# Transformer network: causal attention, mixture of experts, hyperbolic attention, feed-forward

A Trainium2 kernel in Tile, and a series of changes to it. Each change is traced through the code, then its result is given.

The 8192 tokens are held in SBUF as 16 groups of 512, the tiles `xg`, and every block adds its result into them. In `causal_attention` a step loop walks 128 units, one per group, head group and sequence: step n computes the queries of two heads of unit n + 2's head group and the scores of unit n, transposes the weights of unit n - 1, and multiplies each finished pair of units by the values in `mix`. The PSUM tags `pj`, `s`, `pT` and `av` have 2, 3, 2 and 1 slots of one bank each, which is all eight banks. The PE does the matmuls and transposes, VectorE and ScalarE empty PSUM, and pieces of other work are spread over the steps through the lists `at` and `pieces`. Data dependencies between tiles yield the semaphores, and `tc.manual_schedule` keeps the loop's PE instructions in code order.

## The inputs

The reference program's inputs, by name, type and shape:

~~~text
L0_attn_x: float32 [32, 256, 128]
L0_attn_Wkqv: float32 [16, 128, 264]
L0_attn_bkqv: float32 [16, 264]
L0_attn_Wp: float32 [128, 128]
L0_attn_bp: float32 [128]
L0_ffn_gate_w: float32 [16, 128]
L0_ffn_e_bias: float32 [16]
L0_ffn_gate_proj: float32 [16, 64, 128]
L0_ffn_up_proj: float32 [16, 64, 128]
L0_ffn_down_proj: float32 [16, 128, 64]
L0_ffn_shared_gate_w: float32 [64, 128]
L0_ffn_shared_up_w: float32 [64, 128]
L0_ffn_shared_down_w: float32 [128, 64]
L1_attn_wq: float32 [128, 128]
L1_attn_wk: float32 [128, 128]
L1_attn_wv: float32 [128, 128]
L1_attn_wo: float32 [128, 128]
L1_ffn_w1: float32 [128, 512]
L1_ffn_b1: float32 [512]
L1_ffn_w2: float32 [512, 128]
L1_ffn_b2: float32 [128]
~~~

## The kernel

This version passes the check below. Parts that the changes do not touch are left out, as marked.

~~~python
import math
from contextlib import ExitStack
import concourse.bass as bass
import concourse.tile as tile
from concourse import mybir
from concourse._compat import with_exitstack
from concourse.masks import make_identity
F32 = mybir.dt.float32
BF16 = mybir.dt.bfloat16
AF = mybir.ActivationFunctionType
ALU = mybir.AluOpType
AX = mybir.AxisListType
PSUM = bass.MemoryType.PSUM
P = 128
B, N, D = 32, 256, 128
T = B * N
TG = 4
GT = TG * P
NG = T // GT
QUAD = 4
EPS = 1e-5
H = 16
DH = D // H
ROWS = 32
HG = P // ROWS
NHG = H // HG
NE, INTER = 16, 64
NPG = 4
TOP_K, TOPK_GROUP, SCALING = 4, 2, 2.5
WIDTH = 512
MASKED = -1e30
NEAREST, FARTHEST = 1.01, 1e10
class Net:
    def __init__(self, ctx, tc, w, out):
        self.tc, self.nc, self.w, self.out = tc, tc.nc, w, out
        nc = self.nc
        self.const = const = ctx.enter_context(tc.tile_pool(name="const", bufs=1))
        self.ident = const.tile([P, P], F32, name="ident")
        make_identity(nc, self.ident)
        self.eps = const.tile([P, 1], F32, name="eps")
# ... lines 41 to 43 left out
        for g in range(NG):
            t = const.tile([P, TG, D], F32, name=f"x{g}")
            eng = nc.sync if g % 2 == 0 else nc.gpsimd
            eng.dma_start(out=t, in_=x[g * GT : (g + 1) * GT, :].rearrange("(t p) d -> p t d", p=P))
            self.xg.append(t)
    def load(self, pool, name, eng=None):
        src = self.w[name]
        t = pool.tile(list(src.shape), F32, name=f"w_{name}")
        (eng or self.nc.scalar).dma_start(out=t, in_=src)
        return t
    def load_row(self, pool, name):
        src = self.w[name]
        t = pool.tile([P, src.shape[1]], F32, name=f"w_{name}")
        self.nc.scalar.dma_start(out=t, in_=src[0, :].partition_broadcast(P))
        return t
    def stats(self, pool, quad):
        nc = self.nc
        n = QUAD * TG
        mv = pool.tile([P, n, 2], F32, tag="mv", name=f"mv{quad}")
        for i in range(n):
            st = pool.tile([P, nc.vector.BN_STATS_DIM], F32, tag="st", bufs=4, name=f"st{quad}_{i}")
            nc.vector.bn_stats(st, self.xg[quad * QUAD + i // TG][:, i % TG, :])
            nc.vector.bn_aggr(mv[:, i, :], st)
        rstd = pool.tile([P, n], F32, tag="rstd", name=f"rstd{quad}")
# ... lines 68 to 70 left out
    def normed(self, pool, psum, tag, g, mv, rstd, bufs=2):
        nc = self.nc
        xn = pool.tile([P, TG, D], F32, tag="xn", bufs=2, name=f"xn{g}")
# ... lines 74 to 78 left out
        ps = psum.tile([P, GT], F32, tag=tag, name=f"xnT_ps{g}")
        for t in range(TG):
            nc.tensor.transpose(ps[:, t * P : (t + 1) * P], xn[:, t, :], self.ident)
        xT = pool.tile([P, GT], F32, tag="xT", bufs=bufs, name=f"xT{g}")
        nc.scalar.copy(xT, ps)
        return xT
    def add_transposed(self, pool, psum, tag, g, yT):
        nc = self.nc
        ps = psum.tile([P, TG, D], F32, tag=tag, name=f"y_ps{g}")
        for t in range(TG):
            nc.tensor.transpose(ps[:, t, :], yT[:, t * P : (t + 1) * P], self.ident)
        nc.vector.tensor_add(self.xg[g], ps, self.xg[g])
    def value_tiles(self, pool, n):
        nc = self.nc
        tiles = []
        for i in range(2):
            va = pool.tile([P, n, H, ROWS], F32, name=f"va{i}")
            nc.gpsimd.memset(va, 0.0)
            nc.gpsimd.memset(va[:, :, :, DH : DH + 1], 1.0)
            tiles.append(va)
        return tiles
    def causal_attention(self, prep):
        nc, tc = self.nc, self.tc
        scale = 1.0 / math.sqrt(D)
        with (
            tc.tile_pool(name="a0w", bufs=1) as wp,
            tc.tile_pool(name="a0", bufs=2) as pool,
            tc.tile_pool(name="a0ps", bufs=2, space=PSUM) as psum,
        ):
            w_v = wp.tile([P, D], F32, name="w_v")
            m_all = wp.tile([P, H, D], F32, name="m_all")
            m_bias = wp.tile([P, H], F32, name="m_bias")
            c_w = wp.tile([P, H], F32, name="c_w")
            c_0 = wp.tile([P, H], F32, name="c_0")
            bv, bp = self.load_row(wp, "bv"), self.load_row(wp, "bp")
            ones = wp.tile([P, P], F32, name="ones")
            nc.gpsimd.memset(ones, 1.0)
            mask = wp.tile([P, N], F32, name="mask")
# ... lines 117 to 124 left out
            for i in range(2):
                half = [
                    pool.tile([P, HG, N], F32, tag=t, bufs=3, name=f"{n}{i}").rearrange("p h (l d) -> p (h l) d", l=2)
                    for t, n in (("p1", "wq"), ("pa", "wk"))
                ]
                for h in range(0, H // 2, HG):
                    for x, n, eng in zip(half, ("wq", "wk"), (nc.scalar, nc.sync)):
                        o = i * H // 2 + h
                        eng.dma_start(out=x[:, h : h + HG], in_=self.w[n][:, o : o + HG])
                halves.append(half)
            bk, bq = self.load(wp, "bk"), self.load(wp, "bq")
            nc.scalar.dma_start(out=w_v, in_=self.w["wv"])
            vecs = psum.tile([P, 3, H], F32, tag="pj", name="vecs")
            for h in range(0, H, HG):
                wq, wk = (x[:, h % (H // 2) : h % (H // 2) + HG] for x in halves[h // (H // 2)])
                ps = psum.tile([P, HG, D], F32, tag="s", bufs=3, name=f"m_ps{h}")
                for j in range(HG):
                    nc.tensor.matmul(ps[:, j], wq[:, j], wk[:, j], start=True, stop=True)
                nc.scalar.copy(m_all[:, h : h + HG], ps)
            for h in range(H):
                wq, wk = (x[:, h % (H // 2)] for x in halves[h // (H // 2)])
                nc.tensor.matmul(vecs[:, 0, h : h + 1], wk, bq[:, h : h + 1], start=True, stop=True)
                nc.tensor.matmul(vecs[:, 1, h : h + 1], wq, bk[:, h : h + 1], start=True, stop=True)
            bb = wp.tile([P, H], F32, name="bb")
            nc.vector.tensor_mul(bb, bq, bk)
            nc.tensor.matmul(vecs[:, 2], ones, bb, start=True, stop=True)
            nc.vector.tensor_copy(m_bias, vecs[:, 0])
            nc.vector.tensor_copy(c_w, vecs[:, 1])
            nc.vector.tensor_copy(c_0, vecs[:, 2])
            stat = {}
            def statistics(g):
                q = g // QUAD
                if q not in stat:
                    stat[q] = [
                        pool.tile([P, QUAD * TG] + x, F32, tag=n, name=f"{n}{q}") for n, x in (("mv", [2]), ("rstd", []))
                    ]
                for t in range(TG):
                    st = pool.tile([P, nc.vector.BN_STATS_DIM], F32, tag="st", bufs=4, name=f"st{g}_{t}")
                    nc.vector.bn_stats(st, self.xg[g][:, t, :])
                    nc.vector.bn_aggr(stat[q][0][:, (g % QUAD) * TG + t, :], st)
            def deviations(q):
                mv, rstd = stat[q]
                nc.scalar.activation(rstd, mv[:, :, 1], AF.Sqrt, bias=self.eps)
                nc.vector.reciprocal(rstd, rstd)
            def normed(g):
                mv, rstd = stat[g // QUAD]
                xn = pool.tile([P, TG, D], F32, tag="xn", bufs=2, name=f"xn{g}")
# ... lines 172 to 179 left out
                oT = pool.tile([P, NHG, GT], F32, tag="oT", name=f"oT{g}")
                groups[g] = {"g": g, "xn": xn, "va": vas[g % 2], "oT": oT}
            def tokens(g):
                ps = psum.tile([P, GT], F32, tag="pj", name=f"xnT_ps{g}")
                for t in range(TG):
                    nc.tensor.transpose(ps[:, t * P : (t + 1) * P], groups[g]["xn"][:, t, :], self.ident)
                xT = groups[g]["xT"] = pool.tile([P, GT], F32, tag="xT", name=f"xT{g}")
                nc.scalar.copy(xT, ps)
            def values(g):
                G = groups[g]
                v_ps = psum.tile([P, TG, D], F32, tag="pj", name=f"v_ps{g}")
                for t in range(TG):
                    nc.tensor.matmul(v_ps[:, t, :], G["xT"][:, t * P : (t + 1) * P], w_v, start=True, stop=True)
                nc.vector.tensor_add(
                    G["va"][:, :, :, 0:DH],
                    v_ps.rearrange("p t (h d) -> p t h d", h=H),
                    bv.rearrange("p (h d) -> p h d", h=H).unsqueeze(1).to_broadcast([P, TG, H, DH]),
                )
            def constants(g):
                G = groups[g]
                c_ps = psum.tile([P, TG, H], F32, tag="pj", name=f"c_ps{g}")
                for t in range(TG):
                    nc.tensor.matmul(c_ps[:, t, :], G["xT"][:, t * P : (t + 1) * P], c_w, start=True, stop=True)
                cs = G["cs"] = pool.tile([P, TG, H], F32, tag="cs", name=f"cs{g}")
                nc.vector.tensor_add(cs, c_ps, c_0.unsqueeze(1).to_broadcast([P, TG, H]))
                nc.vector.tensor_scalar(cs, cs, scale, None, ALU.mult)
            def queries(G, hg, js):
                if js[0] == 0:
                    tTs[G["g"], hg] = pool.tile([P, HG, GT], F32, tag="tT", bufs=3, name=f"tT{G['g']}_{hg}")
                for j in js:
                    h = hg * HG + j
                    ps = psum.tile([P, GT], F32, tag="pj", name=f"t_ps{G['g']}_{h}")
                    nc.tensor.matmul(ps, m_all[:, h], G["xT"], start=True, stop=True)
                    nc.scalar.activation(tTs[G["g"], hg][:, j], ps, AF.Identity, bias=m_bias[:, h : h + 1])
            def scores(G, hg, i, tT, between):
# ... lines 215 to 218 left out
                lo = pool.tile([P, 2, HG], F32, tag="lo", bufs=3, name=f"lo_{name}")
                p0 = pool.tile([P, HG, P], F32, tag="p0", bufs=3, name=f"p0_{name}")
                p1 = pool.tile([P, HG, N], F32, tag="p1", bufs=3, name=f"p1_{name}")
                def masked(out, x, m, accum):
                    nc.vector.tensor_tensor_reduce(
                        out=out, in0=x, in1=m, scale=-scale, scalar=3e38, op0=ALU.add, op1=ALU.min, accum_out=accum
                    )
                s0 = psum.tile([P, HG, P], F32, tag="s", bufs=3, name=f"s0_{name}")
                for j in range(HG):
                    nc.tensor.matmul(s0[:, j], tT[:, j, o : o + P], xT[:, o : o + P], start=True, stop=True)
                for j in range(HG):
                    masked(p0[:, j], s0[:, j], mask[:, P:], lo[:, 0, j : j + 1])
                between[0]()
                for j in range(0, HG, 2):
                    s = psum.tile([P, 2, N], F32, tag="s", bufs=3, name=f"s1_{name}_{j}")
                    for l in range(2):
                        nc.tensor.matmul(
                            s[:, l], tT[:, j + l, o + P : o + N], xT[:, o : o + N], start=True, stop=True
                        )
                    for l in range(2):
                        masked(p1[:, j + l], s[:, l], mask, lo[:, 1, j + l : j + l + 1])
                    between[1 + j // 2]()
                cs = G["cs"][:, 2 * i : 2 * i + 2, hs]
                nc.vector.tensor_sub(lo, lo, cs)
                nc.vector.tensor_add(lo, lo, cs)
                for j in range(0, HG, 2):
                    for p, c in ((p0, 0), (p1, 1)):
                        for l in (j, j + 1):
                            nc.scalar.activation(
                                p[:, l], p[:, l], AF.Exp, bias=lo[:, c, l : l + 1], scale=-1.0
                            )
                return p0, p1
            def turn(name, p0, p1):
                pa = pool.tile([P, HG, N], F32, tag="pa", bufs=3, name=f"pa_{name}")
                pb = pool.tile([P, HG, P], F32, tag="pb", bufs=3, name=f"pb_{name}")
                def first(j, copy):
                    ps = psum.tile([P, 2, N], F32, tag="pT", name=f"pa_ps_{name}_{j}")
                    for l in range(2):
                        nc.tensor.transpose(ps[:, l, 0:P], p0[:, j + l], self.ident)
                        nc.tensor.transpose(ps[:, l, P:], p1[:, j + l, 0:P], self.ident)
                    copy(pa[:, j : j + 2], ps)
                def second():
                    ps = psum.tile([P, HG, P], F32, tag="pT", name=f"pb_ps_{name}")
                    for j in range(HG):
                        nc.tensor.transpose(ps[:, j], p1[:, j, P:], self.ident)
                    nc.vector.tensor_copy(pb, ps)
                return (pa, pb), (lambda: first(0, nc.vector.tensor_copy), lambda: first(2, nc.scalar.copy), second)
            def mix(pair):
                G, hg = pair[0][:2]
                av = psum.tile([P, 2, N], F32, tag="av", bufs=1, name=f"av{G['g']}_{hg}")
                va = G["va"]
                for _, _, i, pa, pb in pair:
                    for k in range(2):
                        for j in range(HG):
                            nc.tensor.matmul(
                                av[j * ROWS : (j + 1) * ROWS, i, k * P :], va[:, 2 * i + k, hg * HG + j, :],
                                pb[:, j] if k else pa[:, j], start=k == 0, stop=k == 1,
                            )
                nc.scalar.copy(G["oT"][:, hg], av.rearrange("p i n -> p (i n)"))
            def divided(G, i):
                g, oT = G["g"], G["oT"]
                sa = G["sa", i] = pool.tile([P, 2, H, DH], F32, tag="sa", name=f"sa{g}_{i}")
                for k in range(2):
                    o_ps = psum.tile([P, H, ROWS], F32, tag="pj", name=f"o_ps{g}_{i}_{k}")
                    for hg in range(NHG):
                        nc.tensor.transpose(
                            o_ps[:, hg * HG : (hg + 1) * HG, :].rearrange("p h r -> p (h r)"),
                            oT[:, hg, (2 * i + k) * P : (2 * i + k + 1) * P],
                            self.ident,
                        )
                    rs = pool.tile([P, H, 1], F32, tag="rs", name=f"rs{g}_{i}_{k}")
                    nc.vector.reciprocal(rs, o_ps[:, :, DH : DH + 1])
                    nc.vector.tensor_mul(sa[:, k], o_ps[:, :, 0:DH], rs.to_broadcast([P, H, DH]))
            def turned_back(G):
                sT_ps = psum.tile([P, GT], F32, tag="pj", name=f"sT_ps{G['g']}")
                for i in range(2):
                    for k in range(2):
                        nc.tensor.transpose(
                            sT_ps[:, (2 * i + k) * P : (2 * i + k + 1) * P],
                            G["sa", i][:, k].rearrange("p h d -> p (h d)"), self.ident,
                        )
                sT = G["sT"] = pool.tile([P, GT], F32, tag="sT", bufs=1, name=f"sT{G['g']}")
                nc.scalar.copy(sT, sT_ps)
            def projected(G):
                pr = psum.tile([P, TG, D], F32, tag="pj", name=f"pr{G['g']}")
                for t in range(TG):
                    nc.tensor.matmul(pr[:, t, :], G["sT"][:, t * P : (t + 1) * P], w_p, start=True, stop=True)
                x = self.xg[G["g"]]
                nc.vector.tensor_add(x, pr, x)
            units = [(g, hg, i) for g in range(NG) for hg in range(NHG) for i in range(2)]
            per = NHG * 2
            last = len(units)
            groups, tTs, pieces, pair = {}, {}, [], []
            at = [[] for _ in range(last + 2)]
            for g in range(1, NG):
                for f, n in ((normed, 7), (tokens, 6), (values, 4), (constants, 2)):
                    at[g * per - n].append(lambda f=f, g=g: f(g))
            for g in range(QUAD, NG):
                at[g // QUAD * QUAD * per - 12 + g % QUAD].append(lambda g=g: statistics(g))
            for q in range(1, NG // QUAD):
                at[q * QUAD * per - 8].append(lambda q=q: deviations(q))
            for g in range(NG - 1):
                n = (g + 1) * per
                at[n + 2].append(lambda g=g: divided(groups[g], 0))
                at[n + 4].append(lambda g=g: divided(groups[g], 1))
                at[n + 6].append(lambda g=g: turned_back(groups[g]))
                at[n + 8].append(lambda g=g: projected(groups[g]))
                if (g + 1) % QUAD == 0:
                    at[n + 8].append(lambda g=g: pieces.extend(self.preparation(g // QUAD, prep, psum, "pj")))
            def step(n, scored):
                later = units[n + 2] if n + 2 < last else None
                if later:
                    queries(groups[later[0]], later[1], (2 * later[2], 2 * later[2] + 1))
                half, between = None, (lambda: None,) * 3
                if scored:
                    G, hg, i, p0, p1 = scored
                    turned, between = turn(f"{G['g']}_{hg}_{i}", p0, p1)
                    half = (G, hg, i, *turned)
                new = None
                if n < last:
                    g, hg, i = units[n]
                    new = (groups[g], hg, i, *scores(groups[g], hg, i, tTs[g, hg], between))
                else:
                    for f in between:
                        f()
                if len(pair) == 2:
                    mix(pair)
                    pair.clear()
                if half:
                    pair.append(half)
                for f in at[n]:
                    f()
                if pieces:
                    pieces.pop(0)()
                return new
# ... lines 354 to 358 left out
            for js in ((0, 1), (2, 3)):
                queries(groups[0], 0, js)
            values(0)
            constants(0)
            scored = None
            with tc.manual_schedule(engines={mybir.EngineType.PE}):
                for n in range(last + 2):
                    scored = step(n, scored)
            G = groups[NG - 1]
            for i in range(2):
                divided(G, i)
            turned_back(G)
            projected(G)
    def routing_tiles(self, keep, dram):
        nc = self.nc
        ng = NE // NPG
        self.gate_w, self.e_bias = self.load(keep, "gate_w", nc.gpsimd), self.load_row(keep, "e_bias")
        self.before = {}
        for m in (NE, ng):
            self.before[m] = keep.tile([P, m, m], F32, name=f"before{m}")
            nc.gpsimd.memset(self.before[m], 1.0)
            nc.gpsimd.affine_select(
                out=self.before[m], in_=self.before[m], pattern=[[1, m], [-1, m]], compare_op=ALU.is_gt,
                fill=0.0, base=0, channel_multiplier=0,
            )
        self.xt = [dram.tile([P, GT], F32, name=f"xt{g}") for g in range(NG)]
        self.rows = [dram.tile([NE, GT], F32, name=f"rows{g}") for g in range(NG)]
    def expert_weights(self, keep):
        eng = self.nc.gpsimd
        self.w_e = {n: self.load(keep, n, eng) for n in ("w_g", "w_u", "w_d", "s_g", "s_u", "s_d")}
    def preparation(self, quad, pool, psum, tag):
        nc = self.nc
        n = QUAD * TG
        ng = NE // NPG
        groups = range(quad * QUAD, (quad + 1) * QUAD)
        def tile_of(name, shape):
            return pool.tile(shape, F32, tag=name, name=f"{name}{quad}")
# ... lines 396 to 398 left out
        def statistics(g):
            for t in range(TG):
                st = pool.tile([P, nc.vector.BN_STATS_DIM], F32, tag="rst", bufs=2, name=f"rst{g}_{t}")
                nc.vector.bn_stats(st, self.xg[g][:, t, :])
                nc.vector.bn_aggr(mv[:, (g % QUAD) * TG + t, :], st)
        def deviations():
            nc.scalar.activation(rstd, mv[:, :, 1], AF.Sqrt, bias=self.eps)
            nc.vector.reciprocal(rstd, rstd)
        parts = {}
        def normed(g):
            xn = parts["xn"] = pool.tile([P, TG, D], F32, tag="rxn", name=f"rxn{g}")
            for t in range(TG):
                i = (g % QUAD) * TG + t
                nc.gpsimd.tensor_scalar(
                    xn[:, t, :], self.xg[g][:, t, :], mv[:, i, 0:1], rstd[:, i : i + 1], ALU.subtract, ALU.mult
                )
        def tokens(g):
            ps = psum.tile([P, GT], F32, tag=tag, name=f"rxT_ps{g}")
            for t in range(TG):
                nc.tensor.transpose(ps[:, t * P : (t + 1) * P], parts["xn"][:, t, :], self.ident)
            xT = parts["xT"] = pool.tile([P, GT], F32, tag="rxT", name=f"rxT{g}")
            nc.scalar.copy(xT, ps)
            nc.sync.dma_start(out=self.xt[g], in_=xT)
        def scored(g):
            xT = parts["xT"]
            logits = psum.tile([P, TG, NE], F32, tag=tag, name=f"logits{g}")
            for t in range(TG):
                nc.tensor.matmul(
                    logits[:, t, :], xT[:, t * P : (t + 1) * P], self.gate_w, start=True, stop=True
                )
            part = slice((g % QUAD) * TG, (g % QUAD + 1) * TG)
            nc.scalar.activation(s[:, part], logits, AF.Tanh, scale=0.5)
        def compare(part, x, m, out, name):
# ... lines 432 to 434 left out
            gt = pool.tile([P, k, m, m], F32, tag=f"gt{m}", name=f"gt{name}")
            nc.vector.tensor_tensor(gt, b, a, ALU.is_gt)
            eq = pool.tile([P, k, m, m], F32, tag=f"eq{m}", name=f"eq{name}")
# ... lines 438 to 461 left out
        def weights(g):
            part = slice((g % QUAD) * TG, (g % QUAD + 1) * TG)
            rank = pool.tile([P, n, NE], F32, tag="rank", name=f"rank{g}")
# ... lines 465 to 467 left out
            tot = pool.tile([P, TG, 1], F32, tag="tot", name=f"tot{g}")
# ... lines 469 to 472 left out
        def turned(g):
            ps = psum.tile([NE, GT], F32, tag=tag, name=f"wT_ps{g}")
            for t in range(TG):
                nc.tensor.transpose(ps[:, t * P : (t + 1) * P], wt[:, (g % QUAD) * TG + t, :], self.ident)
            wT = pool.tile([NE, GT], F32, tag="wT", name=f"wT{g}")
            nc.scalar.copy(wT, ps)
            nc.sync.dma_start(out=self.rows[g], in_=wT)
        def each(f):
            return [lambda g=g: f(g) for g in groups]
        return [
            *each(statistics), deviations,
            *(lambda f=f, g=g: f(g) for g in groups for f in (normed, tokens, scored)), best_groups,
            *(lambda f=f, g=g: f(g) for g in groups for f in (weights, turned)),
        ]
    def survey_tiles(self, keep, dram):
        self.w_qkv, self.w_o = self.load(keep, "w_qkv", self.nc.sync), self.load(keep, "w_o", self.nc.sync)
        self.xc = [dram.tile([P, GT], F32, name=f"xc{g}") for g in range(NG)]
        self.rv = keep.tile([P, NG, TG], F32, name="rv")
        self.ra = keep.tile([P, NG, TG, 2, H], F32, name="ra")
        self.ends = keep.tile([P, 2, NG], F32, name="ends")
        self.flag = keep.tile([1, 1], mybir.dt.int32, name="flag")
    def survey(self, pool, psum, g):
        nc = self.nc
        mv = pool.tile([P, TG, 2], F32, tag="smv", name=f"smv{g}")
        xn = pool.tile([P, TG, D], F32, tag="sxn", bufs=1, name=f"sxn{g}")
        for t in range(TG):
            st = pool.tile([P, nc.vector.BN_STATS_DIM], F32, tag="sst", bufs=4, name=f"sst{g}_{t}")
# ... lines 500 to 505 left out
        ps = psum.tile([P, GT], F32, tag="w", name=f"xc_ps{g}")
        for t in range(TG):
            nc.tensor.transpose(ps[:, t * P : (t + 1) * P], xn[:, t, :], self.ident)
        xc = pool.tile([P, GT], F32, tag="sxc", name=f"sxc{g}")
        nc.scalar.copy(xc, ps)
        nc.sync.dma_start(out=self.xc[g], in_=xc)
        n2 = pool.tile([P, TG, 2 * H], F32, tag="sn2", name=f"sn2_{g}")
        for i in range(2):
            qk = psum.tile([P, 2, 2 * D], F32, tag="w", name=f"sqk{g}_{i}")
            for t in range(2):
                nc.tensor.matmul(
                    qk[:, t], xc[:, (2 * i + t) * P : (2 * i + t + 1) * P], self.w_qkv[:, 0 : 2 * D],
                    start=True, stop=True,
                )
            sq = pool.tile([P, 2, 2 * D], F32, tag="ssq", bufs=1, name=f"ssq{g}_{i}")
# ... lines 521 to 530 left out
    def survey_result(self, pool, psum):
        nc = self.nc
        least = pool.tile([P, 1], F32, tag="least", name="least")
        most = pool.tile([P, 1], F32, tag="most", name="most")
# ... lines 535 to 539 left out
        ps = psum.tile([1, P], F32, tag="w", name="flag_ps")
        nc.tensor.transpose(ps, least, self.ident)
        nc.vector.tensor_reduce(self.flag, ps, AX.X, ALU.min)
    def experts(self, prep):
        nc, tc = self.nc, self.tc
        NCH = NE * INTER // P
        w_g, w_u, w_d, s_g, s_u, s_d = (self.w_e[n] for n in ("w_g", "w_u", "w_d", "s_g", "s_u", "s_d"))
        with (
            tc.tile_pool(name="mo", bufs=2) as pool,
            tc.tile_pool(name="mops", bufs=2, space=PSUM) as psum,
        ):
            def fetched(g):
                xT = pool.tile([P, GT], F32, tag="xT", bufs=3, name=f"bxT{g}")
                nc.sync.dma_start(out=xT, in_=self.xt[g])
                wb = pool.tile([P, NCH, GT], F32, tag="wb", bufs=3, name=f"wb{g}")
# ... lines 555 to 561 left out
                return xT, wb
            pieces = self.preparation(NG // QUAD - 1, prep, psum, "w")
            ready = fetched(0)
            for g in range(NG):
                xT, wb = ready
                y_ps = psum.tile([P, GT], F32, tag="y", name=f"y_ps{g}")
                for c in range(NCH + 1):
                    if c == 1 and g + 1 < NG:
                        ready = fetched(g + 1)
                    shared = c == NCH
# ... lines 572 to 575 left out
                    g_ps = psum.tile([P, GT], F32, tag="g", name=f"g_ps{g}_{c}")
                    nc.tensor.matmul(g_ps[:m, :], wg, xT, start=True, stop=True)
                    u_ps = psum.tile([P, GT], F32, tag="u", name=f"u_ps{g}_{c}")
                    nc.tensor.matmul(u_ps[:m, :], wu, xT, start=True, stop=True)
                    act = pool.tile([P, GT], F32, tag="act", bufs=3, name=f"act{g}_{c}")
                    nc.scalar.activation(act[:m, :], g_ps[:m, :], AF.Silu)
# ... lines 582 to 587 left out
                yT = pool.tile([P, GT], F32, tag="yT", name=f"yT{g}")
# ... lines 589 to 592 left out
    def queue_after(self, ins, last):
        if last is not None:
            self.tc.add_manual_dep(
                ins.ins, last.ins.name,
                mybir.DependencyInfo(mybir.DependencyClass.NoSync, mybir.DependencyReason.DATA),
                reason="order of the activation tables",
            )
        return ins
    def hyperbolic_attention(self):
        nc, tc = self.nc, self.tc
        PART = 10
        USED = 14
        FAR = float(2**24)
        LIMIT = 3.5e5
        with (
            tc.tile_pool(name="a1w", bufs=1) as wp,
            tc.tile_pool(name="a1", bufs=2) as pool,
            tc.tile_pool(name="a1ps", bufs=2, space=PSUM) as psum,
        ):
# ... lines 612 to 614 left out
            for i in range(3):
                va = wp.tile([P, 2, H, ROWS], F32, name=f"va{i}")
                nc.gpsimd.memset(va, 0.0)
                nc.gpsimd.memset(va[:, :, :, DH : DH + 1], 1.0)
                vas.append(va)
            qa = wp.tile([P, 2, H, ROWS], F32, name="qa")
            nc.gpsimd.memset(qa, 0.0)
            nc.gpsimd.memset(qa[:, :, :, 9:10], 2.0)
            ka = wp.tile([P, 2, H, ROWS], F32, name="ka")
            nc.gpsimd.memset(ka, 0.0)
            nc.gpsimd.memset(ka[:, :, :, 8:9], 2.0)
            only_b = wp.tile([P, 1], F32, name="only_b")
            only_a = wp.tile([P, 1], F32, name="only_a")
            row_of = wp.tile([P, ROWS], F32, name="row_of")
# ... lines 629 to 633 left out
            def front(b, xT):
                o = (b % 2) * N
                qk = psum.tile([P, 2, 2, D], F32, tag="m", name=f"qk{b}")
                v_ps = psum.tile([P, 2, D], F32, tag="m", name=f"v1_ps{b}")
                for t in range(2):
                    xt = xT[:, o + t * P : o + (t + 1) * P]
                    nc.tensor.matmul(qk[:, t, :, :], xt, w_qkv[:, 0 : 2 * D], start=True, stop=True)
                    nc.tensor.matmul(v_ps[:, t, :], xt, w_qkv[:, 2 * D :], start=True, stop=True)
                va = vas[b % 3]
                heads = qk.rearrange("p t s (h d) -> p t s h d", h=H)
# ... lines 644 to 650 left out
                sq = pool.tile([P, 2, 2, H, DH], F32, tag="sq", bufs=1, name=f"sq{b}")
                for s, x in enumerate((qa, ka)):
                    nc.gpsimd.tensor_mul(sq[:, s], x[:, :, :, 0:DH], x[:, :, :, 0:DH])
                n2 = pool.tile([P, 2, 2, H], F32, tag="n2", bufs=1, name=f"n2_{b}")
                nc.vector.tensor_reduce(n2, sq, AX.X, ALU.add)
                nc.gpsimd.tensor_scalar(n2[:, 1], n2[:, 1], 1.0 / 16, None, ALU.mult)
                a = pool.tile([P, 2, 2, H], F32, tag="a", bufs=1, name=f"a{b}")
# ... lines 658 to 662 left out
                r = pool.tile([P, 2, 2, H], F32, tag="r", bufs=1, name=f"r{b}")
# ... lines 664 to 666 left out
                def col(x, s):
                    return x[:, s].unsqueeze(3)
# ... lines 669 to 679 left out
            def turn(b):
                qA = pool.tile([P, NHG, N], F32, tag="qA", name=f"qA{b}")
                qB = pool.tile([P, NHG, N], F32, tag="qB", name=f"qB{b}")
                kT = pool.tile([P, NHG, N], F32, tag="kT", name=f"kT1_{b}")
                for x in (ka, qa):
                    for hg in range(0, NHG, 2):
                        ps = psum.tile([P, 2, N], F32, tag="m", name=f"T1_ps{b}_{hg}")
                        for j in range(2):
                            for t in range(2):
                                nc.tensor.transpose(
                                    ps[:, j, t * P : (t + 1) * P],
                                    x[:, t, (hg + j) * HG : (hg + j + 1) * HG, :].rearrange("p h r -> p (h r)"),
                                    self.ident,
                                )
                        if x is ka:
                            nc.vector.tensor_copy(kT[:, hg : hg + 2], ps)
                        else:
                            nc.scalar.mul(qA[:, hg : hg + 2], ps, only_a)
                            if hg:
                                nc.vector.tensor_scalar(qB[:, hg : hg + 2], ps, only_b, None, ALU.mult)
                            else:
                                nc.scalar.mul(qB[:, hg : hg + 2], ps, only_b)
                return qA, qB, kT
            def pair(b, hg, j, rows_of, tt):
                qA, qB, kT = rows_of
                tiles = {
                    (part, i): psum.tile([P, 2, N], F32, tag="sc", bufs=6, name=f"sc{part}{b}_{hg}_{j + i}")
                    for part in "AB" for i in range(2)
                }
                for kc in range(2):
                    for part, q, r0 in (("A", qA, j), ("B", qB, (j + 2) % HG)):
                        for i in range(2):
                            rows = slice((r0 + i) * ROWS, (r0 + i + 1) * ROWS)
                            nc.tensor.matmul(
                                tiles[part, i][:, kc], kT[rows, hg, kc * P : (kc + 1) * P], q[rows, hg],
                                start=True, stop=True,
                            )
                for i in range(2):
# ... lines 718 to 725 left out
            def mix(b, hg, c, va, oT):
                av = psum.tile([P, N], F32, tag="m", name=f"av1_{b}_{hg}")
                for kc in range(2):
                    for j in range(HG):
                        nc.tensor.matmul(
                            av[j * ROWS : (j + 1) * ROWS, :], va[:, kc, hg * HG + j, :], c[:, j, kc, :],
                            start=kc == 0, stop=kc == 1,
                        )
                if hg % 2:
                    nc.vector.tensor_copy(oT[:, hg, :], av)
                else:
                    nc.scalar.copy(oT[:, hg, :], av)
            def merge(b, oT):
                g, t0 = b // 2, b % 2 * 2
                sa = pool.tile([P, 2, H, DH], F32, tag="sa", name=f"sa1_{b}")
                for k in range(2):
                    o_ps = psum.tile([P, H, ROWS], F32, tag="m", name=f"o1_ps{b}_{k}")
# ... lines 743 to 748 left out
                    rs = pool.tile([P, H, 1], F32, tag="rs", name=f"rs1_{b}_{k}")
                    nc.vector.reciprocal(rs, o_ps[:, :, DH : DH + 1])
                    nc.vector.tensor_mul(sa[:, k], o_ps[:, :, 0:DH], rs.to_broadcast([P, H, DH]))
                sT_ps = psum.tile([P, N], F32, tag="m", name=f"sT1_ps{b}")
# ... lines 753 to 756 left out
                sT = pool.tile([P, N], F32, tag="sT", name=f"sT1_{b}")
                nc.scalar.copy(sT, sT_ps)
                pr = psum.tile([P, 2, D], F32, tag="m", name=f"pr1_{b}")
                for k in range(2):
                    nc.tensor.matmul(pr[:, k, :], sT[:, k * P : (k + 1) * P], w_o, start=True, stop=True)
                x = self.xg[g][:, t0 : t0 + 2, :]
                nc.vector.tensor_add(x, pr, x)
            acts = None
            def statistics(quad):
                nonlocal acts
                n = QUAD * TG
                mv = pool.tile([P, n, 2], F32, tag="mv", name=f"mv{quad}")
                for i in range(n):
                    st = pool.tile([P, nc.vector.BN_STATS_DIM], F32, tag="st", bufs=4, name=f"st{quad}_{i}")
                    nc.vector.bn_stats(st, self.xg[quad * QUAD + i // TG][:, i % TG, :])
                    nc.vector.bn_aggr(mv[:, i, :], st)
                rstd = pool.tile([P, n], F32, tag="rstd", name=f"rstd{quad}")
# ... lines 774 to 777 left out
            def begin(b):
                g = b // 2
                if b % 2 == 0:
                    xTs[g] = self.normed(pool, psum, "m", g, *stat)
                return front(b, xTs[g])
# ... lines 783 to 786 left out
            for b in range(B + 1):
# ... lines 788 to 790 left out
                if last:
# ... lines 792 to 800 left out
                    oT = pool.tile([P, NHG, N], F32, tag="oT", bufs=1, name=f"oT1_{b - 1}")
                for hg in range(NHG):
                    if b < B:
                        tt = pool.tile([P, HG, 2, N], F32, tag="tt", bufs=5, name=f"tt{b}_{hg}")
                        for j in range(0, HG, 2):
                            pair(b, hg, j, rows_of, tt)
                        v = pool.tile([P, HG, 2, N], F32, tag="v", bufs=6, name=f"v{b}_{hg}")
# ... lines 808 to 824 left out
    def far_attention(self):
        nc, tc = self.nc, self.tc
        w_qkv, w_o = self.w_qkv, self.w_o
        with (
            tc.tile_pool(name="a2w", bufs=1) as wp,
            tc.tile_pool(name="a2", bufs=2) as pool,
            tc.tile_pool(name="a2ps", bufs=2, space=PSUM) as psum,
        ):
            vas = []
            for i in range(3):
                va = wp.tile([P, 2, H, ROWS], F32, name=f"fva{i}")
# ... lines 836 to 838 left out
            qa = wp.tile([P, 2, H, ROWS], F32, name="fqa")
            ka = wp.tile([P, 2, H, ROWS], F32, name="fka")
            nc.vector.memset(qa, 0.0)
            nc.vector.memset(ka, 0.0)
            rstd = wp.tile([P, NG, TG], F32, name="frstd")
            nc.scalar.activation(rstd, self.rv, AF.Sqrt)
            xcs = {}
            def centred(g):
                xcs[g] = pool.tile([P, GT], F32, tag="xc", name=f"fxc{g}")
                nc.sync.dma_start(out=xcs[g], in_=self.xc[g])
            def chunks(b):
                return b // 2, slice(b % 2 * 2, b % 2 * 2 + 2)
            def factors(g):
                co = pool.tile([P, TG, 2, H], F32, tag="co", name=f"co{g}")
# ... lines 853 to 857 left out
            def queries_keys(b):
                g, ts = chunks(b)
                qk = psum.tile([P, 2, 2, D], F32, tag="m", name=f"fqk{b}")
# ... lines 861 to 866 left out
            def scaled(b, heads, co):
                g, ts = chunks(b)
                for s, x in enumerate((qa, ka)):
                    f = co[:, ts, s].unsqueeze(3).to_broadcast([P, 2, H, DH])
                    nc.vector.tensor_mul(x[:, :, :, 0:DH], heads[:, :, s], f)
# ... lines 872 to 878 left out
            def values(b):
                g, ts = chunks(b)
                v_ps = psum.tile([P, 2, D], F32, tag="m", name=f"fv_ps{b}")
                for t in range(2):
                    i = ts.start + t
                    nc.tensor.matmul(
                        v_ps[:, t], xcs[g][:, i * P : (i + 1) * P], w_qkv[:, 2 * D :], start=True, stop=True
                    )
                def scaled_values():
                    for t in range(2):
                        nc.scalar.mul(
                            vas[b % 3][:, t, :, 0:DH], v_ps[:, t].rearrange("p (h d) -> p h d", h=H),
                            rstd[:, g, ts.start + t : ts.start + t + 1],
                        )
                return scaled_values
            def turned(b, x, hg):
                ps = psum.tile([P, 2, N], F32, tag="m", name=f"fT_ps{b}_{hg}")
# ... lines 896 to 903 left out
            def row_tiles(b):
                return [pool.tile([P, NHG, N], F32, tag=t, name=f"f{t}{b}") for t in ("qT", "kT")]
            def scores(b, hg, rows_of):
                qT, kT = rows_of
                tiles = [psum.tile([P, 2, 2, N], F32, tag="sc", bufs=3, name=f"fs{b}_{hg}_{i}") for i in range(2)]
# ... lines 909 to 916 left out
            def clamped(tile, tt, v, i):
                hs = slice(2 * i, 2 * i + 2)
                nc.vector.tensor_scalar(tt[:, hs], tile, -4.0, 0.0, ALU.mult, ALU.max)
                nc.vector.scalar_tensor_tensor(v[:, hs], tile, 0.5, tt[:, hs], ALU.subtract, ALU.mult)
            def mixed(b, hg, c):
                av = psum.tile([P, N], F32, tag="m", name=f"fav{b}_{hg}")
# ... lines 923 to 930 left out
            def outputs(b, k, sa):
                o_ps = psum.tile([P, H, ROWS], F32, tag="m", name=f"fo_ps{b}_{k}")
# ... lines 933 to 938 left out
                def divided():
                    rs = pool.tile([P, H, 1], F32, tag="rs", name=f"frs{b}_{k}")
                    nc.vector.reciprocal(rs, o_ps[:, :, DH : DH + 1])
                    nc.vector.tensor_mul(sa[:, k], o_ps[:, :, 0:DH], rs.to_broadcast([P, H, DH]))
                return divided
            def turned_outputs(b, sa, sT):
                ps = psum.tile([P, N], F32, tag="m", name=f"fsT_ps{b}")
# ... lines 946 to 950 left out
            def projected(b, sT):
                g, ts = chunks(b)
                pr = psum.tile([P, 2, D], F32, tag="m", name=f"fpr{b}")
                for k in range(2):
                    nc.tensor.matmul(pr[:, k, :], sT[:, k * P : (k + 1) * P], w_o, start=True, stop=True)
                x = self.xg[g][:, ts, :]
                return lambda: nc.vector.tensor_add(x, pr, x)
            def root(who, i):
                if who:
                    nc.scalar.activation(who[1][i], who[1][i], AF.Sqrt, scale=-4.0)
            def log(who, i):
                if who:
                    nc.scalar.activation(who[1][i], who[1][i], AF.Ln, bias=1.0)
            def power(who, i):
                if who:
                    nc.scalar.activation(who[1][i], who[1][i], AF.Exp, scale=-1.0)
            def added(who, i):
                if who:
                    for j in range(HG):
                        nc.gpsimd.tensor_add(who[1][i][:, j], who[1][i][:, j], who[0][i][:, j])
            def product(who, i):
                return mixed(who[2], i, who[1][i]) if who else idle
            def idle():
                pass
            oTs, cos = {}, {0: factors(0)}
            centred(0)
            def run():
# ... lines 978 to 987 left out
                for b in range(B + 2):
# ... lines 989 to 992 left out
                    if pv:
                        oTs[pv[2]] = pool.tile([P, NHG, N], F32, tag="oT", name=f"foT{pv[2]}")
                    if pp:
                        sa = pool.tile([P, 2, H, DH], F32, tag="sa", name=f"fsa{pp[2]}")
                        sT = pool.tile([P, N], F32, tag="sT", name=f"fsT{pp[2]}")
                    if b % 2 == 0 and b + 2 < B:
                        centred(b // 2 + 1)
                    def first(s):
                        if now:
                            tts.append(pool.tile([P, HG, 2, N], F32, tag="tt", bufs=6, name=f"ft{b}_{s}"))
                            vs.append(pool.tile([P, HG, 2, N], F32, tag="v", bufs=7, name=f"fv{b}_{s}"))
                            clamped(tiles[0], tts[s], vs[s], 0)
# ... lines 1005 to 1013 left out
                    def turn_into(to, x, evict):
                        return [
                            (lambda hg=hg, ps=turned(ahead, x, hg), f=evict[hg // 2]: f(to[:, hg : hg + 2], ps))
                            for hg in range(0, NHG, 2)
                        ]
# ... lines 1019 to 1079 left out
    def feed_forward(self):
        nc, tc = self.nc, self.tc
        NCH = WIDTH // P
        with (
            tc.tile_pool(name="ffw", bufs=1) as wp,
            tc.tile_pool(name="ff", bufs=2) as pool,
            tc.tile_pool(name="ffps", bufs=2, space=PSUM) as psum,
        ):
            w1, b1, w2, b2 = (self.load(wp, n) for n in ("w1", "b1", "w2", "b2"))
            for g in range(NG):
# ... lines 1090 to 1092 left out
                y_ps = psum.tile([P, GT], F32, tag="y", name=f"f_ps{g}")
                for c in range(NCH):
                    h_ps = psum.tile([P, GT], F32, tag="h", bufs=3, name=f"h_ps{g}_{c}")
                    nc.tensor.matmul(h_ps, w1[:, c * P : (c + 1) * P], xT, start=True, stop=True)
                    h = pool.tile([P, GT], F32, tag="h", bufs=3, name=f"h{g}_{c}")
                    nc.scalar.activation(h, h_ps, AF.Relu, bias=b1[:, c : c + 1])
                    nc.tensor.matmul(y_ps, w2[:, c, :], h, start=c == 0, stop=c == NCH - 1)
                yT = pool.tile([P, GT], F32, tag="yT", name=f"fT{g}")
# ... lines 1101 to 1103 left out
    def store(self, g):
        self.nc.sync.dma_start(
            out=self.out[g * GT : (g + 1) * GT, :].rearrange("(t p) d -> p t d", p=P), in_=self.xg[g]
        )
@with_exitstack
def tile_net(ctx: ExitStack, tc: tile.TileContext, w: dict[str, bass.AP], out: bass.AP):
    net = Net(ctx, tc, w, out)
    with (
        tc.tile_pool(name="keep", bufs=1) as keep,
        tc.tile_pool(name="keepdr", bufs=1, space=bass.MemoryType.DRAM) as dram,
    ):
        with tc.tile_pool(name="ew", bufs=1) as ew, tc.tile_pool(name="prep", bufs=1) as prep:
# ... lines 1116 to 1156 left out
def kernel(**inputs):
# ... lines 1158 to 1161 left out
    w = {
        name: nc.dram_tensor(f"in_{name}", a.shape, mybir.dt.from_np(a.dtype), kind="ExternalInput").ap()
        for name, a in arrays.items()
    }
    out = nc.dram_tensor("out", (T, D), F32, kind="ExternalOutput").ap()
# ... lines 1167 to 1171 left out
~~~

## The check

Each version is built for the chip and then run in the instruction-level simulator with its race detector on. The run must end, and the outputs must be finite and agree with the reference within bounds. A version can fail by a data race (a PSUM bank conflict among them), a semaphore race, a deadlock, NaN or inf, wrong values, a read of memory that it has not written, or a refusal by the build. The simulator fills memory that was never written with NaN and refuses most reads of bytes that still belong to an earlier tile. Tile gives a tile its slot at its first write; tiles of one tag take their slots in the order in which the code first writes them, while other ready work may be reordered; a deadlock over slots is found when the kernel is built.

## Change 1, to the kernel above

~~~diff
--- before.py
+++ after.py
@@ -332,8 +332,7 @@
                 half, between = None, (lambda: None,) * 3
                 if scored:
                     G, hg, i, p0, p1 = scored
-                    turned, between = turn(f"{G['g']}_{hg}_{i}", p0, p1)
-                    half = (G, hg, i, *turned)
+                    half, between = turn(f"{G['g']}_{hg}_{i}", p0, p1)
                 new = None
                 if n < last:
                     g, hg, i = units[n]
@@ -345,7 +344,7 @@
                     mix(pair)
                     pair.clear()
                 if half:
-                    pair.append(half)
+                    pair.append((G, hg, i, *half))
                 for f in at[n]:
                     f()
                 if pieces:
~~~

The change keeps `turn`'s first result in `half` as it stands and joins `G`, `hg` and `i` to it only at `pair.append`, after the call of `scores`. Two things are to be checked: whether `G`, `hg` and `i` at `pair.append` name the unit unpacked from `scored`, and whether `mix` puts each entry's `pa` and `pb` with its own slices of `va` and `av`.

`G, hg, i, p0, p1 = scored` names unit n - 1. For n below 128, `g, hg, i = units[n]` then rebinds `hg` and `i`; `G` keeps its value. At `pair.append((G, hg, i, *half))` the group is right, but `hg` and `i` belong to unit n.

`mix` takes `hg` from `pair[0]`, appended at an odd n, where units n - 1 and n share it. For n below 128 each entry's `i` is inverted: odd n appends 1, even n appends 0. The 63 mixes up to step 127 fill both halves of `av`, but set each sequence's weights against the other's `va`. Those values are wrong, yet outputs are compared only after the run.

Step 127 appends `i` = 1. Step 128 rebinds nothing, and unit 127 gives 1 again. The mix at step 129 writes half 1 twice and half 0 never. `nc.scalar.copy(G["oT"][:, hg], av.rearrange("p i n -> p (i n)"))` reads both. With `bufs=1`, half 0 still belongs to the previous head group's `av`, so this read is refused.

Verdict: it reads memory that it has not written, or goes out of bounds.

Result: the version read memory that it had not written, or went out of bounds.

~~~text
RuntimeError: Attempt to read data for psum tensor av15_3_10972 (id: 1266) accessed memory that's potentially conflicting with
  - av15_2_10906 (line 268, id: 1260)
~~~

## Change 2, to the kernel above

~~~diff
--- before.py
+++ after.py
@@ -361,7 +361,7 @@
             values(0)
             constants(0)
             scored = None
-            with tc.manual_schedule(engines={mybir.EngineType.PE}):
+            if True:
                 for n in range(last + 2):
                     scored = step(n, scored)
             G = groups[NG - 1]
~~~

The change replaces the `tc.manual_schedule` block for the PE with `if True:`, so the scheduler orders the PE instructions of the `step` loop. Two things are to be checked: whether in `mix` no `start=True` matmul on `av` comes between another group's two matmuls in the same bank and quadrant, and whether the tiles of tags `pj`, `s`, `pT` and `av` get slots without a deadlock.

For each entry `mix` issues k = 0 over columns 0 to 255 of half `i` and k = 1 over columns 128 to 255, each `j` on its own 32 partitions. `av` is 512 fp32, one bank, so a `start=True` for the second entry clears bits that the first entry's group uses; the Trainium skill's PSUM page gives bank and quadrant as the cleared region. The dependency tracking keeps any two accesses to one bank of a tensor in traced order, so the first entry's k = 1 precedes the second's k = 0. The other tags occupy the other seven banks.

A `pj`, `s`, `pT` or `av` tile is read out by code that precedes the next first write in its tag: one open tile against 2, 3, 2 and 1 slots. In SBUF, `pa` and `pb` use all their slots: up to three are open when `mix` is called, against `bufs=3`, and the code first writes the next one only after that call. `xT`, `cs`, `oT` and `sa` likewise have at most two open against two slots. First writes of a tag keep code order, so the earliest unissued instruction waits only on earlier ones, and no circle closes.

Verdict: it passes the check.

Result: the version passed the check.

## Change 3, on top of change 2

~~~diff
--- before.py
+++ after.py
@@ -332,8 +332,7 @@
                 half, between = None, (lambda: None,) * 3
                 if scored:
                     G, hg, i, p0, p1 = scored
-                    turned, between = turn(f"{G['g']}_{hg}_{i}", p0, p1)
-                    half = (G, hg, i, *turned)
+                    half, between = turn(f"{G['g']}_{hg}_{i}", p0, p1)
                 new = None
                 if n < last:
                     g, hg, i = units[n]
@@ -345,7 +344,7 @@
                     mix(pair)
                     pair.clear()
                 if half:
-                    pair.append(half)
+                    pair.append((G, hg, i, *half))
                 for f in at[n]:
                     f()
                 if pieces:
~~~

The change leaves `half` as the tile pair from `turn` and builds the full tuple with `G`, `hg` and `i` at `pair.append`, in the version without `tc.manual_schedule`. Two things are to be checked: whether `hg` and `i` hold the scored unit's values past `g, hg, i = units[n]`, and whether `mix` writes each unit's product to the half of `av` that `divided` later reads for it.

`units` has `i` innermost: unit 2m has `i` = 0, unit 2m + 1 has `i` = 1. Step n unpacks unit n - 1 from `scored`, and `g, hg, i = units[n]` overwrites `hg` and `i` while n is below `last` = 16 * 4 * 2 = 128. Past that line they are unit n's, so step 127 appends unit 126 with `i` = 1.

Half `i` of `av` becomes columns `i` * 256 onward of `oT`, which `divided` reads for sequence `i`. Up to step 127 a mixed pair carries 1 and 0, so both halves are written, exchanged. That fault of values shows only in finished outputs.

Step 128 has no new unit, so unit 127 keeps its own `i` = 1. The last pair, mixed at step 129, carries 1 and 1. No matmul writes half 0 of this `av`, whatever order the scheduler gives the PE. The `nc.scalar.copy` in `mix` reads all 512 columns, and in the single slot 256 of them are still the preceding tile's. The read is refused.

Verdict: it reads memory that it has not written, or goes out of bounds.

Result: the version read memory that it had not written, or went out of bounds.

~~~text
RuntimeError: Attempt to read data for psum tensor av15_3_10970 (id: 1266) accessed memory that's potentially conflicting with
  - av15_2_10904 (line 268, id: 1260)
~~~

## Change 4, to the kernel above

~~~diff
--- before.py
+++ after.py
@@ -362,8 +362,9 @@
             constants(0)
             scored = None
             with tc.manual_schedule(engines={mybir.EngineType.PE}):
-                for n in range(last + 2):
+                for n in range(last + 1):
                     scored = step(n, scored)
+            step(last + 1, None)
             G = groups[NG - 1]
             for i in range(2):
                 divided(G, i)
~~~

The change ends the manually scheduled loop one step earlier and issues the final step after the block as `step(last + 1, None)`. Two things are to be checked: whether `step(last, scored)` returns `None`, so that the literal argument matches what the loop passed, and whether the final `mix` and any remaining entry of `pieces` keep their data and slot order when the scheduler places their PE instructions.

`units` has 16 * 4 * 2 = 128 entries. At n = `last` the test `n < last` is false, so `step` returns `new = None`, which is what the loop handed to step 129. `pair` and `pieces` live outside `step`: step 127 appends unit 126, step 128 appends unit 127, and the literal call mixes both.

`preparation` returns 4 + 1 + 12 + 1 + 8 = 26 pieces. The third list arrives at step 104, so step 129 pops its last, `turned` of group 11; the highest index filled in `at` is 120 + 8 = 128. Its four transposes fill a `pj` tile, while `mix` fills `av` in another bank.

In `mix` each k = 1 matmul overlaps its k = 0 columns, and accesses to one bank of a tensor stay in traced order, so no `start=True` splits a group. The previous `av` and every earlier `pj` tile are read by earlier code, and first writes of a tag keep code order. `divided` reads `oT` after `mix`'s copy by data dependency. No wait points forward.

Verdict: it passes the check.

Result: the version passed the check.
